# A change to a kernel

A Trainium2 kernel in Tile for eight cores. Each change is traced through the code before it is run; then its result is given, and at the end why.

## The inputs

From the reference program:

~~~python
kernel_name = 'mk_adj_resnorm_d1_adj_r2_68ea5c'
_drawn_inputs = setup_float32
def setup_float32(seed: int=0):
    np.random.seed(seed)
    _w = jnp.asarray
    def _rec_inputs():
        import jax
        import jax.numpy as jnp
        _gk = jax.random.key(0)
        x = -0.0005207 + 1.001 * jax.random.normal(jax.random.fold_in(_gk, 1), (4096, 128), jnp.float32)
        _a = jax.random.bernoulli(jax.random.fold_in(_gk, 2), 0.000976562, (4096, 4096))
        _a = jnp.logical_or(_a, jnp.eye(4096, dtype=bool))
        _af = _a.astype(jnp.float32)
        adj = _af
        return (x, adj)
    x, adj = _rec_inputs()
    def _L0_gnn_setup():
        import jax, jax.numpy as jnp
        import numpy as np
        N = 4096
        D_IN = 128
        D_OUT = 128
        key = jax.random.key(0)
        k_x, k_a, k_w, k_bias = jax.random.split(key, 4)
        x = jax.random.normal(k_x, (N, D_IN), dtype=jnp.float32)
        A_shape = jax.random.randint(k_a, (N, N), 0, 2).astype(jnp.float32)
        A_shape = A_shape.at[jnp.arange(N), jnp.arange(N)].set(1.0)
        lim = 1.0 / np.sqrt(D_IN)
        W = jax.random.uniform(k_w, (D_OUT, D_IN), jnp.float32, -lim, lim)
        bias = jax.random.uniform(k_bias, (D_OUT,), jnp.float32, -lim, lim)
        b = jnp.ones((1,), dtype=jnp.float32)
        return {'x': x, 'A_shape': A_shape, 'W': W, 'bias': bias, 'b': b}
    _L0_gnn_all = _L0_gnn_setup()
    _L0_gnn_in = {k: v for k, v in _L0_gnn_all.items() if k in ('W', 'bias', 'b')}
    del _L0_gnn_all
    return {'x': x, 'adj': adj, 'L0_gnn_W': _L0_gnn_in['W'], 'L0_gnn_bias': _L0_gnn_in['bias'], 'L0_gnn_b': _L0_gnn_in['b']}
def setup_float32(seed=0):
    import zlib
    import numpy as np
    out = dict(_drawn_inputs(seed))
    spreads = {}
    factors = {}
    for name, (base, spread) in spreads.items():
        noise = np.random.default_rng([zlib.crc32(name.encode()), seed]).standard_normal(out[name].shape)
        drawn = base * np.exp(spread * noise) if base else spread * noise
        out[name] = jnp.asarray(drawn.astype(out[name].dtype))
    for name, factor in factors.items():
        out[name] = (out[name] * factor).astype(out[name].dtype)
    return out
def setup_inputs():
    return {k: jnp.asarray(v).astype(jnp.bfloat16) for k, v in setup_float32(0).items()}
~~~

## The kernel

This version passes the check below.

~~~python
from contextlib import ExitStack
from concourse import bass, mybir
import concourse.masks as masks
from concourse.libnrt import PhysicalAddress, get_dma_mask_from_physical, logical_to_physical_core_id
F32 = mybir.dt.float32
BF = mybir.dt.bfloat16
ACT = mybir.ActivationFunctionType
ALU = mybir.AluOpType
N, D, P, B = 4096, 128, 128, 512
DW = D + 2
RAW = (1, 2)
POOL, SP = mybir.EngineType.Pool, mybir.EngineType.SP
def input_shard_spec():
    return {}
def _route(arm, rank):
    base = arm.logical - arm.logical % 8
    pa = PhysicalAddress.from_phys(logical_to_physical_core_id(base + rank, arm.node_id_4), node_id=arm.node_id_4)
    return pa
def _mask(src, dst):
    return get_dma_mask_from_physical(src.phys, dst.phys)
ORDER = """
S0 xc3 at0 ta0 xc1 xt2 V0 xe2 xc2 tb0 ea0 S1 R3 va0 at2 th1 eb0 R4 xt3 vb0 ex1 xe3 xc4 S2 xt4 th2 e2_1 xe4 et1 ex2
S3 es1 at3 th3 e2_2 oj1 e1_2 et2 ex3 oc1 S4 es2 at5 th4 e2_3 av2 oj2 e1_3 et3 ex4 oc2 S5 es3 X1 av3 th5 aw2 e2_4 oj3
et4 ex5 oc3 S6 xb0 es4 at8 th6 e2_5 oj4 W1 e1_5 et5 ex6 oc4 S7 es5 X2 av5 th7 at1 e2_6 oj5 e1_1 ex7 et6 oc5 av1 es6
wq0 S8 W2 ps0 e2_7 aw1 th8 oj6 aw5 we0 oc6 et7 ex8 ok6 es7 at4 od6 aw3 ld0 ya0 e1_8 oj7 X4 e1_4 aw8 oc7 at7 X3 av4
e1_7 yb0 at6 W4 aw4 pq0 e1_6 av7 aw7 av6 aw6 W3 ra0 rb0 ra1 rb1 pa0 pb0 pc0 pd0 pe0 pf0
""".split()
STEPS = [(0, 0), (1, 0), (1, 1), (2, 0), (2, 1), (3, 0), (4, 0), (3, 1), (0, 1)]
SENT = sorted((1, 2, 3, 4), key=lambda k: max(i for i, st in enumerate(STEPS) if st[0] == k))
def kernel(tc, ins, outs):
    nc = tc.nc
    x, adj, W, bias, b = ins["x"], ins["adj"], ins["L0_gnn_W"], ins["L0_gnn_bias"], ins["L0_gnn_b"]
    out = outs[0]
    pid = nc.sync.partition_id()
    off = [nc.sync.snap(((pid + k) % 8) * B) for k in range(5)]
    with (
        tc.sbuf_pool(name="const", bufs=1) as cp,
        tc.sbuf_pool(name="work", bufs=6) as wp,
        tc.psum_pool(name="ps_s", bufs=1) as ps_s,
        tc.psum_pool(name="ps_a", bufs=2) as ps_a,
        tc.psum_pool(name="ps_e", bufs=1) as ps_e,
        tc.psum_pool(name="ps_o", bufs=1) as ps_o,
        tc.manual_schedule(engines={mybir.EngineType.PE, mybir.EngineType.Activation, mybir.EngineType.DVE,
                                    mybir.EngineType.Pool, mybir.EngineType.SP}),
        ExitStack() as stack,
    ):
        bb = cp.tile([P, 1], BF, name="bb")
        wt = cp.tile([P, D], BF, name="wt")
        bias_b = cp.tile([P, D], BF, name="bias_b")
        xN = cp.tile([P, 4, DW], BF, name="xN")
        xq = {k: cp.tile([P, 4, D], BF, name=f"xq{k}") for k in range(5)}
        x1 = {k: cp.tile([P, 4, DW], BF, name=f"x1_{k}") for k in range(5)}
        xI = xq[0]
        xb = cp.tile([P, 4, D], BF, name="xb")
        aIJ = {k: cp.tile([P, 4, 256 if k == 4 else B], BF, name=f"aij{k}") for k in range(5)}
        aJI = {k: cp.tile([P, 4, 256 if k == 4 else B], BF, name=f"aji{k}") for k in (1, 2, 3, 4)}
        eps = cp.tile([P, 1], F32, name="eps")
        warm = cp.tile([P, B], BF, name="warm")
        idf = cp.tile([P, P], F32, name="idf")
        idb = cp.tile([P, P], BF, name="idb")
        bs = cp.tile([P, 1], F32, name="bs")
        rb = {k: cp.tile([P, 4], F32, name=f"rb{k}") for k in range(5)}
        def load_x(k):
            nc.sync.dma_start(out=xq[k][:].rearrange("p (a t) d -> p a (t d)", t=2),
                              in_=x[bass.ds(off[k], B), :].rearrange("(a p t) d -> p a (t d)", a=2, t=2))
        def load_ij(k):
            nc.sync.dma_start(
                out=aIJ[k][:],
                in_=adj[bass.ds(off[0], B), bass.ds(off[k], B)].rearrange("(t p) j -> p t j", p=P))
        def load_ij0(a):
            nc.sync.dma_start(
                out=aIJ[0][:, 2 * a:2 * a + 2],
                in_=adj[bass.ds(off[0] + 256 * a, 256), bass.ds(off[0], B)].rearrange("(t p) j -> p t j", p=P))
        def load_ji(k):
            for a in range(2):
                nc.sync.dma_start(
                    out=aJI[k][:, 2 * a:2 * a + 2],
                    in_=adj[bass.ds(off[k] + 256 * a, 256), bass.ds(off[0], B)].rearrange("(p t) j -> p t j", t=2))
        def load_x4():
            side = pid // 4
            off4.append(nc.sync.snap(off[4] + side * 256))
            off4.append(nc.sync.snap(off[4] + (1 - side) * 256))
            for a in range(2):
                nc.sync.dma_start(out=xq[4][:, 2 * a:2 * a + 2],
                                  in_=x[bass.ds(off4[a], 256), :].rearrange("(p t) d -> p t d", t=2))
        def load_ij4():
            for a in range(2):
                nc.sync.dma_start(
                    out=aIJ[4][:, 2 * a:2 * a + 2],
                    in_=adj[bass.ds(off[0] + 256 * a, 256), bass.ds(off4[a], 256)].rearrange("(t p) j -> p t j", p=P))
        def load_ji4():
            for a in range(2):
                nc.sync.dma_start(
                    out=aJI[4][:, 2 * a:2 * a + 2],
                    in_=adj[bass.ds(off4[a], 256), bass.ds(off[0] + 256 * a, 256)].rearrange("(p t) j -> p t j", t=2))
        off4 = []
        nc.scalar.preload_act_table(ACT.Sqrt)
        nc.scalar.dma_start(out=bb[:], in_=b[:].partition_broadcast(P))
        nc.gpsimd.memset(warm[:], 0.0)
        nc.gpsimd.memset(xN[:, :, D:DW], 1.0)
        for k in range(5):
            nc.gpsimd.memset(x1[k][:, :, D:DW], 1.0)
        nc.gpsimd.memset(eps[:], 1e-5)
        load_x(0)
        load_x(1)
        load_ij0(0)
        load_x(2)
        load_x(3)
        load_x4()
        load_ij(1)
        load_ji(1)
        nc.sync.dma_start(out=xN[:, :, 0:D], in_=x[bass.ds(off[0], B), :].rearrange("(t p) d -> p t d", p=P))
        load_ij(2)
        load_ji(2)
        load_ij(3)
        load_ji(3)
        load_ij4()
        load_ji4()
        load_ij0(1)
        nc.sync.dma_start(out=wt[:], in_=W[:, :])
        nc.sync.dma_start(out=bias_b[:], in_=bias[:].partition_broadcast(P))
        masks.make_identity(nc, idf[:])
        def warm_up(n):
            wps = ps_e.tile([P, B], F32, name="oj")
            for _ in range(n):
                nc.tensor.matmul(out=wps[:], lhsT=warm[:, 0:P], rhs=warm[:], start=True, stop=True)
        send = {k: cp.tile([P, 4, DW], BF, name=f"send{k}") for k in (1, 2, 3, 4)}
        recv = {k: cp.tile([P, 4, DW], BF, name=f"recv{k}") for k in (1, 2, 3, 4)}
        got = cp.tile([P, 4, DW], BF, name="got")
        every = cp.tile([P, 2, 8, 2 * D], BF, name="every")
        mine = cp.tile([P, 2, 2 * D], BF, name="mine")
        outv = out.rearrange("(r a p t) d -> p a r (t d)", r=8, a=2, t=2)
        cc = stack.enter_context(tc.collective(
            replica_groups=[list(range(8))],
            shared_outs=[rb[k][:] for k in (1, 2, 3, 4)] + [recv[k][:] for k in (1, 2, 3, 4)]
            + [every[:, 0], every[:, 1]], sems=10))
        warm_up(8)
        nc.vector.tensor_copy(out=idb[:], in_=idf[:])
        nc.vector.tensor_scalar(out=bs[:], in0=bb[:], scalar1=0.125, scalar2=None, op0=ALU.mult)
        ss = cp.tile([P, 4], F32, name="ss")
        nrm = cp.tile([P, 4], F32, name="nrm")
        rn = cp.tile([P, 4], F32, name="rn")
        junk = cp.tile([P, D], BF, name="junk")
        junk2 = cp.tile([P, 2, D], BF, name="junk2")
        xnI = cp.tile([P, 4, D], BF, name="xnI")
        xnq = {k: cp.tile([P, 4, D], BF, name=f"xnq{k}") for k in (1, 2, 3, 4) if k not in RAW}
        xnT = {k: cp.tile([P, 4, P], BF, name=f"xnT{k}") for k in range(1, 5)}
        ownT = cp.tile([P, B], BF, name="ownT")
        xnT[0] = ownT[:].rearrange("d (t q) -> d t q", q=P)
        wT = cp.tile([P, D], BF, name="wT")
        for t in (0, 1):
            nc.scalar.activation(out=junk[:], in_=xI[:, t], func=ACT.Square, accum_out=ss[:, t:t + 1])
            nc.vector.scalar_tensor_tensor(out=junk2[:, t], in0=xI[:, 2 + t], scalar=1.0, in1=xI[:, 2 + t],
                                           op0=ALU.mult, op1=ALU.mult, accum_out=ss[:, 2 + t:3 + t])
        nc.scalar.activation(out=nrm[:], in_=ss[:], func=ACT.Sqrt)
        nc.scalar.preload_act_table_set("exp_and_others")
        nc.gpsimd.tensor_copy(out=x1[0][:, :, 0:D], in_=xI[:])
        pt1 = ps_a.tile([P, 4, P], BF, name="at")
        for t in range(4):
            nc.tensor.transpose(out=pt1[:, t], in_=xq[1][:, t], identity=idb[:])
        warm_up(1)
        nc.vector.reciprocal(out=rn[:], in_=nrm[:])
        pt0 = ps_a.tile([P, 4, P], BF, name="at")
        for t in range(4):
            nc.vector.tensor_scalar(out=xnI[:, t], in0=xI[:, t], scalar1=rn[:, t:t + 1], scalar2=None, op0=ALU.mult)
            nc.tensor.transpose(out=pt0[:, t], in_=xnI[:, t], identity=idb[:])
            if t == 0:
                nc.vector.tensor_scalar(out=rb[0][:], in0=rn[:], scalar1=bs[:, 0:1], scalar2=None, op0=ALU.mult)
        nc.vector.tensor_copy(out=ownT[:].rearrange("d (t q) -> d t q", q=P), in_=pt0[:])
        nc.vector.tensor_copy(out=xnT[1][:, 0:4], in_=pt1[:])
        for arm in tc.SwitchCoreId([POOL], n=128):
            for k in (1, 2, 3, 4):
                dst = _route(arm, (arm.logical - k) % 8)
                to, src = rb[k][:], rb[0][:]
                if k == 4:
                    side = ((arm.logical - k) % 8) // 4
                    for a in range(2):
                        g = a ^ side
                        cc.remote_dma(rb[k][:, 2 * a:2 * a + 2], rb[0][:, 2 * g:2 * g + 2], remote_sem=cc.sems[5 + k],
                                      pid=dst.pnc, routing_id=dst.rid, dma_engine_mask=_mask(arm.pa, dst))
                    continue
                cc.remote_dma(to, src, remote_sem=cc.sems[5 + k], pid=dst.pnc, routing_id=dst.rid,
                              dma_engine_mask=_mask(arm.pa, dst))
        def op_V(_):
            for arm in tc.SwitchCoreId([POOL], n=128):
                for k in (1, 2, 3, 4):
                    src = _route(arm, (arm.logical + k) % 8)
                    cc.wait_inc(cc.sems[5 + k], _mask(src, arm.pa).bit_count() * (2 if k == 4 else 1),
                                acquire=[rb[k][:]])
        def op_R(k):
            nc.gpsimd.tensor_tensor(out=xnq[k][:], in0=xq[k][:],
                                    in1=rb[k][:].unsqueeze(2).to_broadcast([P, 4, D]), op=ALU.mult)
        def op_xc(k):
            nc.gpsimd.tensor_copy(out=x1[k][:, :, 0:D], in_=xq[k][:])
        def op_xb(_):
            nc.gpsimd.tensor_tensor(out=xb[:], in0=xI[:], in1=bias_b[:].unsqueeze(1).to_broadcast([P, 4, D]),
                                    op=ALU.add)
        acc = [ps_o.tile([P, 2, DW], F32, name=f"acc{a}") for a in range(2)]
        first = [True, True]
        def accumulate(a, t, lhsT, rhs):
            nc.tensor.matmul(out=acc[a][:, t], lhsT=lhsT, rhs=rhs, start=first[a], stop=True, skip_group_check=True)
            first[a] = False
        T = {}
        def sym(k):
            return 1 <= k <= 3
        own_nat = ownT[:].rearrange("d (a t q) -> d a q t", a=2, t=2)
        def op_S(n):
            k, half = STEPS[n]
            s = ps_s.tile([P, 2, B], F32, name="s")
            T["s", n] = [s[:, 0], ps_e.tile([P, B], F32, name="et")[:]] if n == 0 else s
            for h in range(2):
                bank = T["s", n][h] if n == 0 else s[:, h]
                if sym(k):
                    nc.tensor.matmul(out=bank, lhsT=xnT[k][:, 2 * half + h], rhs=own_nat, start=True, stop=True)
                    continue
                for j in range(2):
                    nc.tensor.matmul(out=bank[:, j * 256:j * 256 + 256], lhsT=xnT[k][:, 2 * h + j],
                                     rhs=own_nat[:, h if k == 4 else half], start=(j == 0), stop=True,
                                     skip_group_check=True)
        def half_step(h):
            tt = wp.tile([P, B], F32, name="tth")
            nc.scalar.activation(out=tt[:], in_=T["s", 0][h], func=ACT.Tanh, scale=bs[:, 0:1])
            if h == 0:
                T["g", 0] = wp.tile([P, 2, B], BF, name="g")
            nc.scalar.activation(out=T["g", 0][:, h], in_=tt[:], func=ACT.Exp, scale=8.0)
        def half_e1(h):
            if h == 0:
                T["e1", 0] = wp.tile([P, 2 * B], BF, name="e1")
            nc.vector.tensor_tensor(out=T["e1", 0][:, h * B:(h + 1) * B], in0=T["g", 0][:, h],
                                    in1=T["at", 0][:, 4 * h:4 * h + 4].rearrange("p c q -> p (c q)"), op=ALU.mult)
        def half_av(h):
            e1 = T["e1", 0][:].rearrange("p (c q t) -> p c t q", q=P, t=2)
            for c in (2 * h, 2 * h + 1):
                for t in range(2):
                    accumulate(STEPS[0][1], t, e1[:, c, t], x1[0][:, c])
        def op_th(n):
            k, half = STEPS[n]
            s = T.pop(("s", n))
            T["tt", n] = tt = wp.tile([P, 2, B], F32, name="tt")
            if k in RAW:
                for h in range(2):
                    c = 2 * half + h
                    nc.scalar.activation(out=tt[:, h], in_=s[:, h], func=ACT.Tanh, scale=rb[k][:, c:c + 1])
            else:
                nc.scalar.activation(out=tt[:], in_=s[:], func=ACT.Tanh, scale=1.0 if k else bs[:, 0:1])
        def op_ex(n):
            tt = T.pop(("tt", n))
            T["g", n] = g = wp.tile([P, 2, B], BF, name="g")
            nc.scalar.activation(out=g[:], in_=tt[:], func=ACT.Exp, scale=8.0)
        def op_at(n):
            k, half = STEPS[n]
            T["at", n] = at = ps_a.tile([P, 8, P], BF, name="at")
            for c in range(8):
                jt, it = (2 * half + c // 4, c % 4) if sym(k) else (c // 2, 2 * half + c % 2)
                if k == 4:
                    it = 2 * (c // 4) + c % 2
                col = 0 if k == 4 else 256 * (jt // 2)
                src = aIJ[k][:, it, col:col + 256].rearrange("p (q t) -> p t q", t=2)[:, jt % 2]
                nc.tensor.transpose(out=at[:, c], in_=src, identity=idb[:])
        def op_e1_(n):
            at = T.pop(("at", n))
            T["e1", n] = e1 = wp.tile([P, 2 * B], BF, name="e1")
            nc.vector.tensor_tensor(out=e1[:], in0=T["g", n][:].rearrange("p h q -> p (h q)"),
                                    in1=at[:].rearrange("p c q -> p (c q)"), op=ALU.mult)
        def first_use(n, a):
            k, half = STEPS[n]
            e1 = T["e1", n][:].rearrange("p (c q t) -> p c t q", q=P, t=2)
            for c in range(4 if k == 0 else 2):
                jt, col = (2 * half + c, 2 * c + a) if sym(k) else (c, c)
                if k == 4:
                    jt = col = 2 * a + c
                for t in range(2):
                    accumulate(a, t, e1[:, col, t], x1[k][:, jt])
        def op_av(n):
            first_use(n, 0)
        def op_aw(n):
            first_use(n, 1)
        def op_e2_(n):
            k, half = STEPS[n]
            T["e2", n] = e2 = wp.tile([P, 2, B], BF, name="e2")
            adj_ji = aJI[k][:].rearrange("p (a t) i -> p a (t i)", a=2) if k == 4 else aJI[k][:, 2 * half:2 * half + 2]
            nc.vector.tensor_tensor(out=e2[:], in0=T["g", n][:], in1=adj_ji, op=ALU.mult)
        def op_et(n):
            e2 = T.pop(("e2", n))
            T["et", n] = et = ps_e.tile([P, 2, 4, P], BF, name="et")
            for h in range(2):
                for it in range(4):
                    nc.tensor.transpose(out=et[:, h, it], in_=e2[:, h, it * P:(it + 1) * P], identity=idb[:])
        def op_es(n):
            et = T.pop(("et", n))
            T["ets", n] = ets = wp.tile([P, 2, 4, P], BF, name="ets")
            nc.vector.tensor_copy(out=ets[:].rearrange("p h t q -> p (h t q)").bitcast(F32),
                                  in_=et[:].rearrange("p h t q -> p (h t q)").bitcast(F32))
        def op_oj(n):
            if STEPS[n][0] == 4:
                return quadrant_oj(n, 0)
            ets = T.pop(("ets", n))
            T["oj", n] = oj = ps_e.tile([P, 2, DW], F32, name="oj")
            for h in range(2):
                for it in range(4):
                    nc.tensor.matmul(out=oj[:, h], lhsT=ets[:, h, it], rhs=xN[:, it],
                                     start=(h == 0 and it == 0), stop=True, skip_group_check=True)
        def quadrant_oj(n, a):
            T["oj", n] = oj = ps_e.tile([P, 2, DW], F32, name="oj")
            for h in range(2):
                for it in range(2):
                    nc.tensor.matmul(out=oj[:, h], lhsT=T["ets", n][:, a, 2 * h + it], rhs=xN[:, 2 * a + it],
                                     start=(h == 0 and it == 0), stop=True, skip_group_check=True)
        def op_oc(n, h=0):
            k, half = STEPS[n]
            half += h
            nc.vector.tensor_copy(out=send[k][:, 2 * half:2 * half + 2], in_=T.pop(("oj", n))[:])
        def op_xt(k):
            T["xt", k] = pt = ps_a.tile([P, 4, P], BF, name="at")
            for q in range(4):
                nc.tensor.transpose(out=pt[:, q], in_=(xq if k in RAW else xnq)[k][:, q], identity=idb[:])
        def op_xe(k):
            nc.vector.tensor_copy(out=xnT[k][:, 0:4], in_=T.pop(("xt", k))[:])
        def op_wq(_):
            T["wq"] = pt = ps_a.tile([P, P], BF, name="at")
            nc.tensor.transpose(out=pt[:], in_=wt[:], identity=idb[:])
        def op_we(_):
            nc.vector.tensor_copy(out=wT[:], in_=T.pop("wq")[:])
        y = []
        def prefill(a):
            y.append(ps_e.tile([P, 2, D], F32, name=("et", "oj")[a]))
            yf = y[a][:].rearrange("p q d -> p (q d)")
            nc.tensor.matmul(out=yf, lhsT=idb[:], rhs=xb[:, 2 * a:2 * a + 2].rearrange("p q d -> p (q d)"),
                             start=True, stop=True, skip_group_check=True)
        rs = cp.tile([P, 2, 2], F32, name="rs")
        st = cp.tile([P, 4, 6], F32, name="st")
        mv = cp.tile([P, 4, 2], F32, name="mv")
        ve = cp.tile([P, 2, 2], F32, name="ve")
        rstd = cp.tile([P, 2, 2], F32, name="rstd")
        nw = cp.tile([P, 2], F32, name="nw")
        nb = cp.tile([P, 1], F32, name="nb")
        def op_pa(a):
            nc.vector.reciprocal(out=rs[:, a], in_=acc[a][:, :, D])
            T["u", a] = u = wp.tile([P, 2, D], BF, name="u")
            nc.vector.tensor_tensor(out=u[:], in0=acc[a][:, :, 0:D],
                                    in1=rs[:, a].unsqueeze(2).to_broadcast([P, 2, D]), op=ALU.mult)
        def op_pb(a):
            T["up", a] = up = ps_a.tile([P, 2, P], BF, name="at")
            for q in range(2):
                nc.tensor.transpose(out=up[:, q], in_=T["u", a][:, q], identity=idb[:])
        def op_pc(a):
            T["uT", a] = uT = wp.tile([P, 2, P], BF, name="uT")
            nc.vector.tensor_copy(out=uT[:], in_=T["up", a][:])
        def op_pd(a):
            for q in range(2):
                nc.tensor.matmul(out=y[a][:, q], lhsT=T["uT", a][:, q], rhs=wT[:], start=False,
                                 stop=True, skip_group_check=True)
        def op_pe(a):
            for q in range(2):
                nc.vector.bn_stats(out=st[:, 2 * a + q], in_=y[a][:, q])
            for q in range(2):
                nc.vector.bn_aggr(out=mv[:, 2 * a + q], in_=st[:, 2 * a + q])
        def op_ld(_):
            nc.scalar.preload_act_table(ACT.Sqrt)
        def op_pf(a):
            nc.scalar.activation(out=ve[:, a], in_=mv[:, 2 * a:2 * a + 2, 1], func=ACT.Sqrt, bias=eps[:])
        def recip_std(a):
            nc.vector.reciprocal(out=rstd[:, a], in_=ve[:, a])
        def norm(a, q):
            nc.vector.tensor_scalar(out=mine[:, a, q * D:(q + 1) * D], in0=y[a][:, q],
                                    scalar1=mv[:, 2 * a + q, 0:1], scalar2=rstd[:, a, q:q + 1],
                                    op0=ALU.subtract, op1=ALU.mult)
        def op_X(k):
            for arm in tc.SwitchCoreId([POOL], n=128):
                rk = arm.logical % 8
                dst = _route(arm, (rk + k) % 8)
                for h in range(2) if k == 4 else [None]:
                    to, src = recv[k][:], send[k][:]
                    if h is not None:
                        g = h ^ (rk // 4)
                        to, src = recv[k][:, 2 * g:2 * g + 2], send[k][:, 2 * h:2 * h + 2]
                    cc.remote_dma(to, src, remote_sem=cc.sems[k - 1], pid=dst.pnc, routing_id=dst.rid,
                                  dma_engine_mask=_mask(arm.pa, dst))
        def op_W(k):
            for arm in tc.SwitchCoreId([POOL], n=128):
                src = _route(arm, (arm.logical % 8 - k) % 8)
                cc.wait_inc(cc.sems[k - 1], _mask(src, arm.pa).bit_count() * (2 if k == 4 else 1),
                            acquire=[recv[k][:]])
        def op_ps(_):
            nc.gpsimd.tensor_tensor(out=got[:], in0=recv[SENT[0]][:], in1=recv[SENT[1]][:], op=ALU.add)
        def op_pq(_):
            nc.gpsimd.tensor_tensor(out=got[:], in0=got[:], in1=recv[SENT[2]][:], op=ALU.add)
        def op_pr(a):
            nc.gpsimd.tensor_tensor(out=got[:, 2 * a:2 * a + 2], in0=got[:, 2 * a:2 * a + 2],
                                    in1=recv[SENT[3]][:, 2 * a:2 * a + 2], op=ALU.add)
        def add_recv(k, a):
            src = got if k == 0 else recv[SENT[3]]
            for t in range(2):
                accumulate(a, t, idb[:], src[:, 2 * a + t])
        def ship(a):
            for arm in tc.SwitchCoreId([POOL, SP], n=128):
                rk = arm.logical % 8
                if rk:
                    dst = _route(arm, 0)
                    cc.remote_dma(every[:, a, rk], mine[:, a], remote_sem=cc.sems[4 + a],
                                  pid=dst.pnc, routing_id=dst.rid, dma_engine_mask=_mask(arm.pa, dst))
                else:
                    tot = sum(_mask(_route(arm, s), arm.pa).bit_count() for s in range(1, 8))
                    cc.wait_inc(cc.sems[4 + a], tot, acquire=[every[:, a]])
                    nc.sync.dma_start(out=outv[:, a, 0], in_=mine[:, a])
                    nc.sync.dma_start(out=outv[:, a, 1:8], in_=every[:, a, 1:8])
        fns = dict(S=op_S, th=op_th, ex=op_ex, at=op_at, e1_=op_e1_, av=op_av, aw=op_aw, e2_=op_e2_, et=op_et,
                   es=op_es, oj=op_oj, oc=op_oc, xt=op_xt, xe=op_xe, X=op_X, W=op_W, ps=op_ps, pq=op_pq, pr=op_pr, xb=op_xb,
                   ok=lambda n: quadrant_oj(n, 1), od=lambda n: op_oc(n, 1),
                   ra=lambda k: add_recv(k, 0), rb=lambda k: add_recv(k, 1), ya=prefill,
                   yb=lambda _: prefill(1), pa=op_pa, pb=op_pb, pc=op_pc, pd=op_pd, pe=op_pe, pf=op_pf,
                   ld=op_ld, xc=op_xc, R=op_R, V=op_V, wq=op_wq, we=op_we,
                   ta=lambda _: half_step(0), tb=lambda _: half_step(1), ea=lambda _: half_e1(0), eb=lambda _: half_e1(1), va=lambda _: half_av(0), vb=lambda _: half_av(1))
        for tok in ORDER:
            cut = -1
            fns[tok[:cut]](int(tok[cut:]))
        op_pa(1)
        recip_std(0)
        norm(0, 0)
        op_pb(1)
        op_pc(1)
        norm(0, 1)
        ship(0)
        op_pd(1)
        op_pe(1)
        op_pf(1)
        recip_std(1)
        norm(1, 0)
        norm(1, 1)
        ship(1)
~~~

## The check

Each version is built for the chip and then run in the instruction-level simulator with its race detector on. The run must end, and the outputs must be finite and agree with the reference within bounds. A version can fail by a data race, a semaphore race, a deadlock, NaN or inf, wrong values, a read of memory that it has not written, or a refusal by the build. The simulator fills memory that was never written with NaN and refuses most reads of bytes that still belong to an earlier tile. Tile gives a tile its slot at its first write; tiles of one tag take their slots in the order in which the code first writes them, while other ready work may be reordered; a deadlock over slots is found when the kernel is built.

## Change 1, to the kernel above

~~~diff
--- before.py
+++ after.py
@@ -8,7 +8,7 @@
 ALU = mybir.AluOpType
 N, D, P, B = 4096, 128, 128, 512
 DW = D + 2
-RAW = (1, 2)
+RAW = (1, 2, 3)
 POOL, SP = mybir.EngineType.Pool, mybir.EngineType.SP
 def input_shard_spec():
     return {}
@@ -19,14 +19,15 @@
 def _mask(src, dst):
     return get_dma_mask_from_physical(src.phys, dst.phys)
 ORDER = """
-S0 xc3 at0 ta0 xc1 xt2 V0 xe2 xc2 tb0 ea0 S1 R3 va0 at2 th1 eb0 R4 xt3 vb0 ex1 xe3 xc4 S2 xt4 th2 e2_1 xe4 et1 ex2
-S3 es1 at3 th3 e2_2 oj1 e1_2 et2 ex3 oc1 S4 es2 at5 th4 e2_3 av2 oj2 e1_3 et3 ex4 oc2 S5 es3 X1 av3 th5 aw2 e2_4 oj3
-et4 ex5 oc3 S6 xb0 es4 at8 th6 e2_5 oj4 W1 e1_5 et5 ex6 oc4 S7 es5 X2 av5 th7 at1 e2_6 oj5 e1_1 ex7 et6 oc5 av1 es6
-wq0 S8 W2 ps0 e2_7 aw1 th8 oj6 aw5 we0 oc6 et7 ex8 ok6 es7 at4 od6 aw3 ld0 ya0 e1_8 oj7 X4 e1_4 aw8 oc7 at7 X3 av4
-e1_7 yb0 at6 W4 aw4 pq0 e1_6 av7 aw7 av6 aw6 W3 ra0 rb0 ra1 rb1 pa0 pb0 pc0 pd0 pe0 pf0
+S0 V0 xc4 ta0 Z0 R4 ea0 tb0 S1 eb0 at1 va0 th1 xc2 xt4 vb0 S2 xe4 ex1 at2 th2 e2_1 et1 e1_1 es1 ex2 S5 e2_2 at6 oj1
+th5 e1_2 oc1 xc3 et2 S4 X1 ex5 es2 th4 at5 e2_5 oj2 ex4 et5 e1_5 oc2 S3 es5 th3 at4 oj5 e2_4 et4 S6 W1 e1_4 oc5 es4
+X2 xc1 at3 ex3 av1 th6 e2_3 oj4 W2 et3 X5 ps0 ex6 oc4 S7 ok4 av5 av4 es3 e2_6 xb0 W5 od4 aw1 X4 th7 e1_3 et6 es6 oj3
+aw5 av2 oc3 ex7 e2_7 at7 X3 W4 oj6 et7 e1_6 pq0 wq0 oc6 es7 we0 aw4 S8 th8 ra0 oj7 X6 W3 av3 ra1 e1_7 av7 ex8 av6
+oc7 at8 aw3 aw7 pa0 pb0 e1_8 ld0 pc0 X7 aw2 aw6 W6 ps1 ya0 pd0 pq1 pe0 aw8 rb0 W7 rb1 pf0 pa1 rc0 yb0 qa0 pb1 pc1
+pd1 qb0 pe1 pf1 rc1 qa1 sh0 qb1 sh1
 """.split()
-STEPS = [(0, 0), (1, 0), (1, 1), (2, 0), (2, 1), (3, 0), (4, 0), (3, 1), (0, 1)]
-SENT = sorted((1, 2, 3, 4), key=lambda k: max(i for i, st in enumerate(STEPS) if st[0] == k))
+STEPS = [(0, 0), (1, 0), (2, 0), (3, 0), (4, 0), (1, 1), (2, 1), (3, 1), (0, 1)]
+SENT = (1, 2, 4, 3)
 def kernel(tc, ins, outs):
     nc = tc.nc
     x, adj, W, bias, b = ins["x"], ins["adj"], ins["L0_gnn_W"], ins["L0_gnn_bias"], ins["L0_gnn_b"]
@@ -35,7 +36,7 @@
     off = [nc.sync.snap(((pid + k) % 8) * B) for k in range(5)]
     with (
         tc.sbuf_pool(name="const", bufs=1) as cp,
-        tc.sbuf_pool(name="work", bufs=6) as wp,
+        tc.sbuf_pool(name="work", bufs=8) as wp,
         tc.psum_pool(name="ps_s", bufs=1) as ps_s,
         tc.psum_pool(name="ps_a", bufs=2) as ps_a,
         tc.psum_pool(name="ps_e", bufs=1) as ps_e,
@@ -124,16 +125,19 @@
             wps = ps_e.tile([P, B], F32, name="oj")
             for _ in range(n):
                 nc.tensor.matmul(out=wps[:], lhsT=warm[:, 0:P], rhs=warm[:], start=True, stop=True)
-        send = {k: cp.tile([P, 4, DW], BF, name=f"send{k}") for k in (1, 2, 3, 4)}
-        recv = {k: cp.tile([P, 4, DW], BF, name=f"recv{k}") for k in (1, 2, 3, 4)}
-        got = cp.tile([P, 4, DW], BF, name="got")
+        parts = [(k, a) for k in (1, 2, 3) for a in range(2)] + [(4, 0)]
+        send = {p: cp.tile([P, 4 if p[0] == 4 else 2, DW], BF, name=f"send{p[0]}{p[1]}") for p in parts}
+        recv = {p: cp.tile([P, 4 if p[0] == 4 else 2, DW], BF, name=f"recv{p[0]}{p[1]}") for p in parts}
+        got = [cp.tile([P, 2, DW], BF, name=f"got{a}") for a in range(2)]
+        def received(k, a):
+            return recv[4, 0][:, 2 * a:2 * a + 2] if k == 4 else recv[k, a][:]
         every = cp.tile([P, 2, 8, 2 * D], BF, name="every")
         mine = cp.tile([P, 2, 2 * D], BF, name="mine")
         outv = out.rearrange("(r a p t) d -> p a r (t d)", r=8, a=2, t=2)
         cc = stack.enter_context(tc.collective(
             replica_groups=[list(range(8))],
-            shared_outs=[rb[k][:] for k in (1, 2, 3, 4)] + [recv[k][:] for k in (1, 2, 3, 4)]
-            + [every[:, 0], every[:, 1]], sems=10))
+            shared_outs=[rb[k][:] for k in (1, 2, 3, 4)] + [recv[p][:] for p in parts]
+            + [every[:, 0], every[:, 1]], sems=13))
         warm_up(8)
         nc.vector.tensor_copy(out=idb[:], in_=idf[:])
         nc.vector.tensor_scalar(out=bs[:], in0=bb[:], scalar1=0.125, scalar2=None, op0=ALU.mult)
@@ -155,19 +159,36 @@
         nc.scalar.activation(out=nrm[:], in_=ss[:], func=ACT.Sqrt)
         nc.scalar.preload_act_table_set("exp_and_others")
         nc.gpsimd.tensor_copy(out=x1[0][:, :, 0:D], in_=xI[:])
-        pt1 = ps_a.tile([P, 4, P], BF, name="at")
-        for t in range(4):
-            nc.tensor.transpose(out=pt1[:, t], in_=xq[1][:, t], identity=idb[:])
-        warm_up(1)
+        def raw_t(k, pool, tag):
+            pt = pool.tile([P, 4, P], BF, name=tag)
+            for t in range(4):
+                nc.tensor.transpose(out=pt[:, t], in_=xq[k][:, t], identity=idb[:])
+            return pt
+        pt = {1: raw_t(1, ps_e, "oj")}
+        T = {}
+        def transposed_adj(n):
+            k, half = STEPS[n]
+            T["at", n] = at = ps_a.tile([P, 8, P], BF, name="at")
+            for c in range(8):
+                jt, it = (2 * half + c // 4, c % 4) if 1 <= k <= 3 else (c // 2, 2 * half + c % 2)
+                if k == 4:
+                    it = 2 * (c // 4) + c % 2
+                col = 0 if k == 4 else 256 * (jt // 2)
+                src = aIJ[k][:, it, col:col + 256].rearrange("p (q t) -> p t q", t=2)[:, jt % 2]
+                nc.tensor.transpose(out=at[:, c], in_=src, identity=idb[:])
+        transposed_adj(0)
         nc.vector.reciprocal(out=rn[:], in_=nrm[:])
         pt0 = ps_a.tile([P, 4, P], BF, name="at")
         for t in range(4):
             nc.vector.tensor_scalar(out=xnI[:, t], in0=xI[:, t], scalar1=rn[:, t:t + 1], scalar2=None, op0=ALU.mult)
             nc.tensor.transpose(out=pt0[:, t], in_=xnI[:, t], identity=idb[:])
-            if t == 0:
+            if t == 3:
                 nc.vector.tensor_scalar(out=rb[0][:], in0=rn[:], scalar1=bs[:, 0:1], scalar2=None, op0=ALU.mult)
         nc.vector.tensor_copy(out=ownT[:].rearrange("d (t q) -> d t q", q=P), in_=pt0[:])
-        nc.vector.tensor_copy(out=xnT[1][:, 0:4], in_=pt1[:])
+        for k, pool, tag in ((2, ps_o, "acc1"), (3, ps_o, "acc0")):
+            pt[k] = raw_t(k, pool, tag)
+        for k in RAW:
+            nc.vector.tensor_copy(out=xnT[k][:], in_=pt[k][:])
         for arm in tc.SwitchCoreId([POOL], n=128):
             for k in (1, 2, 3, 4):
                 dst = _route(arm, (arm.logical - k) % 8)
@@ -176,16 +197,16 @@
                     side = ((arm.logical - k) % 8) // 4
                     for a in range(2):
                         g = a ^ side
-                        cc.remote_dma(rb[k][:, 2 * a:2 * a + 2], rb[0][:, 2 * g:2 * g + 2], remote_sem=cc.sems[5 + k],
+                        cc.remote_dma(rb[k][:, 2 * a:2 * a + 2], rb[0][:, 2 * g:2 * g + 2], remote_sem=cc.sems[8 + k],
                                       pid=dst.pnc, routing_id=dst.rid, dma_engine_mask=_mask(arm.pa, dst))
                     continue
-                cc.remote_dma(to, src, remote_sem=cc.sems[5 + k], pid=dst.pnc, routing_id=dst.rid,
+                cc.remote_dma(to, src, remote_sem=cc.sems[8 + k], pid=dst.pnc, routing_id=dst.rid,
                               dma_engine_mask=_mask(arm.pa, dst))
         def op_V(_):
             for arm in tc.SwitchCoreId([POOL], n=128):
                 for k in (1, 2, 3, 4):
                     src = _route(arm, (arm.logical + k) % 8)
-                    cc.wait_inc(cc.sems[5 + k], _mask(src, arm.pa).bit_count() * (2 if k == 4 else 1),
+                    cc.wait_inc(cc.sems[8 + k], _mask(src, arm.pa).bit_count() * (2 if k == 4 else 1),
                                 acquire=[rb[k][:]])
         def op_R(k):
             nc.gpsimd.tensor_tensor(out=xnq[k][:], in0=xq[k][:],
@@ -200,16 +221,15 @@
         def accumulate(a, t, lhsT, rhs):
             nc.tensor.matmul(out=acc[a][:, t], lhsT=lhsT, rhs=rhs, start=first[a], stop=True, skip_group_check=True)
             first[a] = False
-        T = {}
         def sym(k):
             return 1 <= k <= 3
         own_nat = ownT[:].rearrange("d (a t q) -> d a q t", a=2, t=2)
-        def op_S(n):
+        def op_S(n, part=0):
             k, half = STEPS[n]
             s = ps_s.tile([P, 2, B], F32, name="s")
-            T["s", n] = [s[:, 0], ps_e.tile([P, B], F32, name="et")[:]] if n == 0 else s
-            for h in range(2):
-                bank = T["s", n][h] if n == 0 else s[:, h]
+            T["s", n] = s
+            for h in range(2) if n else [part]:
+                bank = s[:, h]
                 if sym(k):
                     nc.tensor.matmul(out=bank, lhsT=xnT[k][:, 2 * half + h], rhs=own_nat, start=True, stop=True)
                     continue
@@ -219,7 +239,7 @@
                                      skip_group_check=True)
         def half_step(h):
             tt = wp.tile([P, B], F32, name="tth")
-            nc.scalar.activation(out=tt[:], in_=T["s", 0][h], func=ACT.Tanh, scale=bs[:, 0:1])
+            nc.scalar.activation(out=tt[:], in_=T["s", 0][:, h], func=ACT.Tanh, scale=bs[:, 0:1])
             if h == 0:
                 T["g", 0] = wp.tile([P, 2, B], BF, name="g")
             nc.scalar.activation(out=T["g", 0][:, h], in_=tt[:], func=ACT.Exp, scale=8.0)
@@ -247,16 +267,6 @@
             tt = T.pop(("tt", n))
             T["g", n] = g = wp.tile([P, 2, B], BF, name="g")
             nc.scalar.activation(out=g[:], in_=tt[:], func=ACT.Exp, scale=8.0)
-        def op_at(n):
-            k, half = STEPS[n]
-            T["at", n] = at = ps_a.tile([P, 8, P], BF, name="at")
-            for c in range(8):
-                jt, it = (2 * half + c // 4, c % 4) if sym(k) else (c // 2, 2 * half + c % 2)
-                if k == 4:
-                    it = 2 * (c // 4) + c % 2
-                col = 0 if k == 4 else 256 * (jt // 2)
-                src = aIJ[k][:, it, col:col + 256].rearrange("p (q t) -> p t q", t=2)[:, jt % 2]
-                nc.tensor.transpose(out=at[:, c], in_=src, identity=idb[:])
         def op_e1_(n):
             at = T.pop(("at", n))
             T["e1", n] = e1 = wp.tile([P, 2 * B], BF, name="e1")
@@ -307,9 +317,7 @@
                     nc.tensor.matmul(out=oj[:, h], lhsT=T["ets", n][:, a, 2 * h + it], rhs=xN[:, 2 * a + it],
                                      start=(h == 0 and it == 0), stop=True, skip_group_check=True)
         def op_oc(n, h=0):
-            k, half = STEPS[n]
-            half += h
-            nc.vector.tensor_copy(out=send[k][:, 2 * half:2 * half + 2], in_=T.pop(("oj", n))[:])
+            nc.vector.tensor_copy(out=send[STEPS[n]][:, 2 * h:2 * h + 2], in_=T.pop(("oj", n))[:])
         def op_xt(k):
             T["xt", k] = pt = ps_a.tile([P, 4, P], BF, name="at")
             for q in range(4):
@@ -365,47 +373,46 @@
             nc.vector.tensor_scalar(out=mine[:, a, q * D:(q + 1) * D], in0=y[a][:, q],
                                     scalar1=mv[:, 2 * a + q, 0:1], scalar2=rstd[:, a, q:q + 1],
                                     op0=ALU.subtract, op1=ALU.mult)
-        def op_X(k):
+        def op_X(n):
+            p = STEPS[n]
+            sem = cc.sems[parts.index(p)]
             for arm in tc.SwitchCoreId([POOL], n=128):
                 rk = arm.logical % 8
-                dst = _route(arm, (rk + k) % 8)
-                for h in range(2) if k == 4 else [None]:
-                    to, src = recv[k][:], send[k][:]
-                    if h is not None:
-                        g = h ^ (rk // 4)
-                        to, src = recv[k][:, 2 * g:2 * g + 2], send[k][:, 2 * h:2 * h + 2]
-                    cc.remote_dma(to, src, remote_sem=cc.sems[k - 1], pid=dst.pnc, routing_id=dst.rid,
+                dst = _route(arm, (rk + p[0]) % 8)
+                pieces = [(recv[p][:], send[p][:])]
+                if p[0] == 4:
+                    g = rk // 4
+                    pieces = [(recv[p][:, 2 * (h ^ g):2 * (h ^ g) + 2], send[p][:, 2 * h:2 * h + 2]) for h in range(2)]
+                for to, src in pieces:
+                    cc.remote_dma(to, src, remote_sem=sem, pid=dst.pnc, routing_id=dst.rid,
                                   dma_engine_mask=_mask(arm.pa, dst))
-        def op_W(k):
+        def op_W(n):
+            p = STEPS[n]
             for arm in tc.SwitchCoreId([POOL], n=128):
-                src = _route(arm, (arm.logical % 8 - k) % 8)
-                cc.wait_inc(cc.sems[k - 1], _mask(src, arm.pa).bit_count() * (2 if k == 4 else 1),
-                            acquire=[recv[k][:]])
-        def op_ps(_):
-            nc.gpsimd.tensor_tensor(out=got[:], in0=recv[SENT[0]][:], in1=recv[SENT[1]][:], op=ALU.add)
-        def op_pq(_):
-            nc.gpsimd.tensor_tensor(out=got[:], in0=got[:], in1=recv[SENT[2]][:], op=ALU.add)
-        def op_pr(a):
-            nc.gpsimd.tensor_tensor(out=got[:, 2 * a:2 * a + 2], in0=got[:, 2 * a:2 * a + 2],
-                                    in1=recv[SENT[3]][:, 2 * a:2 * a + 2], op=ALU.add)
-        def add_recv(k, a):
-            src = got if k == 0 else recv[SENT[3]]
+                src = _route(arm, (arm.logical - p[0]) % 8)
+                cc.wait_inc(cc.sems[parts.index(p)], _mask(src, arm.pa).bit_count() * (2 if p[0] == 4 else 1),
+                            acquire=[recv[p][:]])
+        def add_on_pool(a, i):
+            nc.gpsimd.tensor_tensor(out=got[a][:], in0=received(SENT[0], a) if i == 1 else got[a][:],
+                                    in1=received(SENT[i], a), op=ALU.add)
+        def add_recv(i, a):
+            src = received(SENT[3], a) if i else got[a][:]
             for t in range(2):
-                accumulate(a, t, idb[:], src[:, 2 * a + t])
+                accumulate(a, t, idb[:], src[:, t])
         def ship(a):
             for arm in tc.SwitchCoreId([POOL, SP], n=128):
                 rk = arm.logical % 8
                 if rk:
                     dst = _route(arm, 0)
-                    cc.remote_dma(every[:, a, rk], mine[:, a], remote_sem=cc.sems[4 + a],
+                    cc.remote_dma(every[:, a, rk], mine[:, a], remote_sem=cc.sems[7 + a],
                                   pid=dst.pnc, routing_id=dst.rid, dma_engine_mask=_mask(arm.pa, dst))
                 else:
                     tot = sum(_mask(_route(arm, s), arm.pa).bit_count() for s in range(1, 8))
-                    cc.wait_inc(cc.sems[4 + a], tot, acquire=[every[:, a]])
+                    cc.wait_inc(cc.sems[7 + a], tot, acquire=[every[:, a]])
                     nc.sync.dma_start(out=outv[:, a, 0], in_=mine[:, a])
                     nc.sync.dma_start(out=outv[:, a, 1:8], in_=every[:, a, 1:8])
-        fns = dict(S=op_S, th=op_th, ex=op_ex, at=op_at, e1_=op_e1_, av=op_av, aw=op_aw, e2_=op_e2_, et=op_et,
-                   es=op_es, oj=op_oj, oc=op_oc, xt=op_xt, xe=op_xe, X=op_X, W=op_W, ps=op_ps, pq=op_pq, pr=op_pr, xb=op_xb,
+        fns = dict(S=op_S, rc=recip_std, qa=lambda a: norm(a, 0), qb=lambda a: norm(a, 1), sh=ship, th=op_th, ex=op_ex, at=transposed_adj, Z=lambda n: op_S(n, 1), e1_=op_e1_, av=op_av, aw=op_aw, e2_=op_e2_, et=op_et,
+                   es=op_es, oj=op_oj, oc=op_oc, xt=op_xt, xe=op_xe, X=op_X, W=op_W, ps=lambda a: add_on_pool(a, 1), pq=lambda a: add_on_pool(a, 2), pr=lambda a: add_on_pool(a, 3), xb=op_xb,
                    ok=lambda n: quadrant_oj(n, 1), od=lambda n: op_oc(n, 1),
                    ra=lambda k: add_recv(k, 0), rb=lambda k: add_recv(k, 1), ya=prefill,
                    yb=lambda _: prefill(1), pa=op_pa, pb=op_pb, pc=op_pc, pd=op_pd, pe=op_pe, pf=op_pf,
@@ -414,17 +421,3 @@
         for tok in ORDER:
             cut = -1
             fns[tok[:cut]](int(tok[cut:]))
-        op_pa(1)
-        recip_std(0)
-        norm(0, 0)
-        op_pb(1)
-        op_pc(1)
-        norm(0, 1)
-        ship(0)
-        op_pd(1)
-        op_pe(1)
-        op_pf(1)
-        recip_std(1)
-        norm(1, 0)
-        norm(1, 1)
-        ship(1)
~~~

### Trace

1. The diff, hunk by hunk.
- RAW gains 3, so `xnq` keeps only key 4. ORDER, STEPS and SENT are new.
- `work` goes from 6 to 8 buffers.
- `send` and `recv` are split into seven parts and `got` into two tiles. There are 13 semaphores.
- Raw transposes for blocks 1, 2 and 3 go into tags `oj`, `acc1` and `acc0`. `transposed_adj(0)` runs before `pt0`. `rb[0]` is written at t == 3.
- The `rb` semaphores move to 9..12.
- `op_S(0)` is split into S0 and Z0. The old `op_at` goes.
- `op_oc`, `op_X`, `op_W`, the Pool adds, `add_recv` and `ship` are re-indexed. The tail moves into ORDER.

2. Semaphore indices. `parts` is (1,0),(1,1),(2,0),(2,1),(3,0),(3,1),(4,0), so `parts.index(p)` gives 0..6. `ship` uses 7 and 8, and `8 + k` gives 9..12. That is 13 distinct semaphores against `sems=13`. Each carries one transfer group and has one wait. For k=4 two pieces are sent and the wait is doubled by `(2 if p[0] == 4 else 1)`. The sender's destination is rk+k and the receiver's source is logical-k modulo 8; these agree.

3. PSUM space. `s` takes 2 banks, `at` two slots of 2 KiB, `et` and `oj` one each, `acc0` and `acc1` one each: 8 banks. The borrowed `raw_t` tile is 4*128*2 = 1024 bytes, smaller than the acc tile's 1040, so no tag grows.

4. Can the borrowed acc slots collide with the accumulators? `pt[3]` sits in `acc0` and `pt[2]` in `acc1`. Their only readers are the DVE copies `xnT[k][:]`, issued before `ea0`. The first acc[0] matmul is in `va0`, which needs `ea0`; acc[1] starts at `aw1`. The slot with bufs=1 passes on after those copies. The first matmul has `start=first[a]`, and the Trainium skill's PSUM page says such a start clears the written bits over the whole bank, so the transposes' residue is not added. Tag `oj`: eight warm-up matmuls, then `pt[1]`, read by its copy, then `oj1`. Nothing waits on a later instruction.

5. S0 and Z0. With n=0, `range(2) if n else [part]` writes bank 0 of a first tile. `ta0` reads `T["s", 0][:, 0]` of that tile. Z0 makes a second tile, which must wait for the tanh in `ta0`, and writes only bank 1. `tb0` reads `[:, 1]` of the second tile. Would either read an unwritten bank? No: `ta0` is traced before Z0 rebinds the key, and `tb0` after. S1 waits for `tb0`, which precedes it.

6. The `at` ring, two slots, in first-write order: adj0, pt0, at1, xt4, at2, at6, at5, at4, at3, at7, wq, at8, pb0, pb1. at1 takes pt0's slot, free after the `ownT` copy. xt4 follows eb0, at2 follows xe4, at6 follows e1_1, at5 follows e1_2, at4 follows e1_5, at3 follows e1_4. at6 holds its slot throughout until e1_6. at7 follows e1_3, wq follows e1_6, at8 follows we0, pb0 follows e1_7, and pb1 follows e1_8 and pc0. Every release stands earlier in ORDER than the write that needs it.

7. The single-slot tags. `s`: S1 th1 S2 th2 S5 th5 S4 th4 S3 th3 S6 th6 S7 th7 S8 th8. `et`: et1 es1 et2 es2 et5 es5 et4 es4 et3 es3 et6 es6 et7 es7 ya0. `oj`: oj1 oc1 oj2 oc2 oj5 oc5 oj4 oc4 ok4 od4 oj3 oc3 oj6 oc6 oj7 oc7 yb0. All strictly alternate, so no slot cycle forms.

8. Producers before consumers. e2_4 follows ex4; e1_3 follows at3 and ex3; oj3 follows es3. `xc1` precedes av1, `xc4` av4, `xc2` av2 and `xc3` av3. xt4 follows R4, which follows V0. th1, th2, th3 and their second halves read `rb[k][:, c]` after V0's acquire. For k=3, raw x times the scale in tanh equals the former `xnq[3]` product. `xt` is used only with 4, whose `xnq` still exists.

9. Completeness of the sums. For acc[0]: va, vb, av1, av5, av4, av2, av3, av7, av6, ra0, ra1, all before pa0. For acc[1]: aw1, aw5, aw4, aw3, aw7, aw2, aw6, aw8, rb0, rb1, all before pa1. No step is missing or doubled. n=8 is (0,1), so its four columns go only to acc[1].

10. Received parts. ps0 needs (1,0) and (2,0): W1 and W2 come before it. pq0 reads `recv[4, 0][:, 0:2]` after W4. ra1 reads recv[3,0] after W3. ps1 follows W5 and W6; pq1 follows W4; rb1 follows W7. SENT = (1,2,4,3) uses each neighbour once. `add_recv` now indexes `src[:, t]`, matching the two-tile slices.

11. Sent parts. `send[STEPS[n]][:, 2 * h:2 * h + 2]` gives 0:2 for the two-tile parts, and od4 fills 2:4 of send[4,0] before X4. For k=4 the pieces `h ^ g` keep the former mapping. X1, X2, X5, X3, X6 and X7 each follow their oc.

12. Might cores wait on one another for ever? Every Wn follows Xn on Pool. X7 needs oc7, oj7 and so PE past ra0, which needs pq0 and W4, but X4 is well before that on every peer. A single global order over all cores meets each wait.

13. Work slots: nine `g` and nine `e1` tiles against 8 buffers. The ninth `g` (ex8) reuses slot 0, free after eb0; the ninth `e1` (e1_8) comes after vb0. `work` holds 15360 bytes per buffer, 122880 in all; const is near 74.5 KB. About 197 KB stands against about 208 KiB, more than 5 KiB clear.

14. The tail. ex8 precedes ld0, so the table change does not strand an Exp. pd0 follows ya0, pc0 and we0; xb0 precedes ya0. pf0, rc0, qa0, qb0, sh0 and pf1, rc1, qa1, qb1, sh1 are in order, and both mine halves are complete before shipping. Pool adds touch only SBUF, and each DVE instruction has at most one PSUM tensor input.

15. No fault was found. The riskiest new access is the acc slots lent to raw transposes; it is closed by the `xnT[k][:]` copies standing before `ea0`, and by `start=first[a]`. Next is the rebinding of `T["s", 0]`, closed by `ta0` preceding Z0. The forecast is that the version passes.

Verdict before the run: it passes the check (chance of passing: 87 in 100).

### Result

The version passed the check.

## Why change 1 passed

A near version read memory that it had not written, or went out of bounds:

~~~text
concourse.bass_interp.WorkerFailure: Worker process crashed during simulation: 1 (exit code 1), 2 (exit code 1), 3 (exit code 1), 4 (exit code 1), 5 (exit code 1), 6 (exit code 1), 7 (exit code 1), 8 (exit code 1)
Worker 1 raised RuntimeError: Attempt to read data for sbuf tensor send2_189 (id: 41) accessed memory that's partially uninitialized
(The other workers' errors are in this exception's `raised`, and on stderr.)
~~~

From that version to this one (the hunks that bear on the fault; 4 others are left out):

~~~diff
--- before.py
+++ after.py
@@ -20,13 +20,13 @@
     return get_dma_mask_from_physical(src.phys, dst.phys)
 ORDER = """
-V0 R4 S0 ta0 Z0 tb0 ea0 S1 th1 xt4 xc2 va0 eb0 at2 xe4 ex1 S4 vb0 at1 e2_1 e1_1 th4 ex4 et1 S2 es1 at4 e2_4 e1_4 xc1
-oj1 th2 ex2 oc1 et4 es4 S5 at7 th5 e2_2 oj4 xc3 av1 ex5 S7 et2 oc4 X2 aw4 e1_2 at5 W2 th7 aw2 ex7 es2 S3 e2_5 e2_7
-oj2 et5 av4 oc2 th3 xc4 ex3 av2 S8 es5 oj5 e1_5 th8 oc5 et7 aw1 ok5 es7 at3 S6 ex8 od5 e2_3 e1_3 oj7 th6 et3 at6 oc7
-X1 W1 e1_7 av5 aw3 es3 at8 oj3 X4 aw7 av7 ex6 ps0 aw5 X3 W4 e1_6 wq0 pq0 oc3 W3 pr0 pr1 aw6 e2_6 we0 e1_8 av6 av3
-ra0 pa0 xb0 ld0 et6 es6 aw8 pb0 pc0 rb0 ya0 pd0 pa1 pe0 oj6 pb1 pf0 oc6 pc1 rc0 yb0 qa0 pd1 qb0 pe1 pf1 rc1 qa1 qb1
-sh0 sh1
+S0 V0 xc4 ta0 Z0 R4 ea0 tb0 S1 eb0 at1 va0 th1 xc2 xt4 vb0 S2 xe4 ex1 at2 th2 e2_1 et1 e1_1 es1 ex2 S5 e2_2 at6 oj1
+th5 e1_2 oc1 xc3 et2 S4 X1 ex5 es2 th4 at5 e2_5 oj2 ex4 et5 e1_5 oc2 S3 es5 th3 at4 oj5 e2_4 et4 S6 W1 e1_4 oc5 es4
+X2 xc1 at3 ex3 av1 th6 e2_3 oj4 W2 et3 X5 ps0 ex6 oc4 S7 ok4 av5 av4 es3 e2_6 xb0 W5 od4 aw1 X4 th7 e1_3 et6 es6 oj3
+aw5 av2 oc3 ex7 e2_7 at7 X3 W4 oj6 et7 e1_6 pq0 wq0 oc6 es7 we0 aw4 S8 th8 ra0 oj7 X6 W3 av3 ra1 e1_7 av7 ex8 av6
+oc7 at8 aw3 aw7 pa0 pb0 e1_8 ld0 pc0 X7 aw2 aw6 W6 ps1 ya0 pd0 pq1 pe0 aw8 rb0 W7 rb1 pf0 pa1 rc0 yb0 qa0 pb1 pc1
+pd1 qb0 pe1 pf1 rc1 qa1 sh0 qb1 sh1
 """.split()
-STEPS = [(0, 0), (1, 0), (1, 1), (2, 0), (2, 1), (4, 0), (3, 0), (3, 1), (0, 1)]
-SENT = sorted((1, 2, 3, 4), key=lambda k: max(i for i, st in enumerate(STEPS) if st[0] == k))
+STEPS = [(0, 0), (1, 0), (2, 0), (3, 0), (4, 0), (1, 1), (2, 1), (3, 1), (0, 1)]
+SENT = (1, 2, 4, 3)
 def kernel(tc, ins, outs):
     nc = tc.nc
@@ -126,7 +126,10 @@
             for _ in range(n):
                 nc.tensor.matmul(out=wps[:], lhsT=warm[:, 0:P], rhs=warm[:], start=True, stop=True)
-        send = {k: cp.tile([P, 4, DW], BF, name=f"send{k}") for k in (1, 2, 3, 4)}
-        recv = {k: cp.tile([P, 4, DW], BF, name=f"recv{k}") for k in (1, 2, 3, 4)}
-        got = cp.tile([P, 4, DW], BF, name="got")
+        parts = [(k, a) for k in (1, 2, 3) for a in range(2)] + [(4, 0)]
+        send = {p: cp.tile([P, 4 if p[0] == 4 else 2, DW], BF, name=f"send{p[0]}{p[1]}") for p in parts}
+        recv = {p: cp.tile([P, 4 if p[0] == 4 else 2, DW], BF, name=f"recv{p[0]}{p[1]}") for p in parts}
+        got = [cp.tile([P, 2, DW], BF, name=f"got{a}") for a in range(2)]
+        def received(k, a):
+            return recv[4, 0][:, 2 * a:2 * a + 2] if k == 4 else recv[k, a][:]
         every = cp.tile([P, 2, 8, 2 * D], BF, name="every")
         mine = cp.tile([P, 2, 2 * D], BF, name="mine")
@@ -315,7 +318,5 @@
                                      start=(h == 0 and it == 0), stop=True, skip_group_check=True)
         def op_oc(n, h=0):
-            k, half = STEPS[n]
-            half += h
-            nc.vector.tensor_copy(out=send[k][:, 2 * half:2 * half + 2], in_=T.pop(("oj", n))[:])
+            nc.vector.tensor_copy(out=send[STEPS[n]][:, 2 * h:2 * h + 2], in_=T.pop(("oj", n))[:])
         def op_xt(k):
             T["xt", k] = pt = ps_a.tile([P, 4, P], BF, name="at")
@@ -373,31 +374,30 @@
                                     scalar1=mv[:, 2 * a + q, 0:1], scalar2=rstd[:, a, q:q + 1],
                                     op0=ALU.subtract, op1=ALU.mult)
-        def op_X(k):
+        def op_X(n):
+            p = STEPS[n]
+            sem = cc.sems[parts.index(p)]
             for arm in tc.SwitchCoreId([POOL], n=128):
                 rk = arm.logical % 8
-                dst = _route(arm, (rk + k) % 8)
-                for h in range(2) if k == 4 else [None]:
-                    to, src = recv[k][:], send[k][:]
-                    if h is not None:
-                        g = h ^ (rk // 4)
-                        to, src = recv[k][:, 2 * g:2 * g + 2], send[k][:, 2 * h:2 * h + 2]
-                    cc.remote_dma(to, src, remote_sem=cc.sems[k - 1], pid=dst.pnc, routing_id=dst.rid,
+                dst = _route(arm, (rk + p[0]) % 8)
+                pieces = [(recv[p][:], send[p][:])]
+                if p[0] == 4:
+                    g = rk // 4
+                    pieces = [(recv[p][:, 2 * (h ^ g):2 * (h ^ g) + 2], send[p][:, 2 * h:2 * h + 2]) for h in range(2)]
+                for to, src in pieces:
+                    cc.remote_dma(to, src, remote_sem=sem, pid=dst.pnc, routing_id=dst.rid,
                                   dma_engine_mask=_mask(arm.pa, dst))
-        def op_W(k):
+        def op_W(n):
+            p = STEPS[n]
             for arm in tc.SwitchCoreId([POOL], n=128):
-                src = _route(arm, (arm.logical % 8 - k) % 8)
-                cc.wait_inc(cc.sems[k - 1], _mask(src, arm.pa).bit_count() * (2 if k == 4 else 1),
-                            acquire=[recv[k][:]])
-        def op_ps(_):
-            nc.gpsimd.tensor_tensor(out=got[:], in0=recv[SENT[0]][:], in1=recv[SENT[1]][:], op=ALU.add)
-        def op_pq(_):
-            nc.gpsimd.tensor_tensor(out=got[:], in0=got[:], in1=recv[SENT[2]][:], op=ALU.add)
-        def op_pr(a):
-            nc.gpsimd.tensor_tensor(out=got[:, 2 * a:2 * a + 2], in0=got[:, 2 * a:2 * a + 2],
-                                    in1=recv[SENT[3]][:, 2 * a:2 * a + 2], op=ALU.add)
-        def add_recv(k, a):
-            src = got if k == 0 else recv[SENT[3]]
+                src = _route(arm, (arm.logical - p[0]) % 8)
+                cc.wait_inc(cc.sems[parts.index(p)], _mask(src, arm.pa).bit_count() * (2 if p[0] == 4 else 1),
+                            acquire=[recv[p][:]])
+        def add_on_pool(a, i):
+            nc.gpsimd.tensor_tensor(out=got[a][:], in0=received(SENT[0], a) if i == 1 else got[a][:],
+                                    in1=received(SENT[i], a), op=ALU.add)
+        def add_recv(i, a):
+            src = received(SENT[3], a) if i else got[a][:]
             for t in range(2):
-                accumulate(a, t, idb[:], src[:, 2 * a + t])
+                accumulate(a, t, idb[:], src[:, t])
         def ship(a):
             for arm in tc.SwitchCoreId([POOL, SP], n=128):
~~~

The easiest place to break was the pairing of each send with the copies that fill its tile. The rule comes from the code and the message: Tile orders accesses as traced, so a send traced ahead of a copy reads bytes that nothing has written.

The near version's `op_X(k)` sent `send[k][:]`, all four columns. With its STEPS, block 2 is steps 3 and 4: `oc3` fills columns 0:2 and `oc4` fills 2:4. Its ORDER reads `et2 oc4 X2`, and `oc3` comes only in `pq0 oc3 W3`. So X2 read columns 0:2 unwritten. The message names `send2_189` as partially uninitialized; the half is derived from the code. X3 also precedes `oc6` there, a further fault by the code (not run).

Here each step owns its tile: `send = {p: cp.tile(` over `parts`. `op_oc` fills `send[STEPS[n]][:, 2 * h:2 * h + 2]`, and `op_X(n)` sends `send[p][:]` with `p = STEPS[n]`. A two-column tile is complete after one `oc`. ORDER puts oc1, oc2, oc5, oc3, oc6 and oc7 before X1, X2, X5, X3, X6 and X7, and both `oc4` and `od4` before X4.

On a chip. No chip run of this version is shown, and a pass in the simulator leaves that open.

The trace in hindsight. The forecast was right. Step 11 decided it: it matched the columns each `oc` fills to what each X sends, and checked their order; step 15 ranked the lent acc slots first, although the near version failed at the send tiles.

False, step 12: "Every Wn follows Xn on Pool" treats the W tokens as Pool waits. The token order holds, but `cc.wait_inc` is called without `block_collective=True`, so it holds no engine itself; later accesses to its `acquire=[recv[p][:]]` buffer wait, such as ps0. The absence of a deadlock still stands.

Recounted and correct: 13 semaphores, 8 PSUM banks, 122880 bytes of work and about 74.5 KB of const. The build settles the doubts over the slot rings; the pass settles those over the borrowed acc tags in the simulator only.

To carry over. When a reordered schedule sends tiles that several copies fill, list for each send every copy into the range it reads and check that all of them are traced before it. When sends become per step, check that the tile split and the step index agree.
